# A change to a kernel

A Trainium2 kernel in raw Bass. Each change is traced through the code before it is run; then its result is given, and at the end why.

## The inputs

From the reference program:

~~~python
kernel_name = 'mk_audio_tower_d2_tok_audfeat1024_r4_b1efff'
~~~

The reference program's inputs, by name, type and shape:

~~~text
x: float32 [64, 1, 750]
L0_tok_w1: float32 [32, 1, 15]
L0_tok_b1: float32 [32]
L0_tok_w2: float32 [64, 32, 7]
L0_tok_b2: float32 [64]
L0_tok_w3: float32 [256, 64, 9]
L0_tok_b3: float32 [256]
L0_tok_w4: float32 [256, 8, 3]
L0_tok_b4: float32 [256]
L0_tok_w5: float32 [256, 256, 1]
L0_tok_b5: float32 [256]
L0_tok_rope_freqs: float32 [8]
L0_tok_norm_w: float32 [256]
L0_attn_w_qkv: float32 [768, 256]
L0_attn_b_qkv: float32 [768]
L0_attn_w_o: float32 [256, 256]
L0_attn_b_o: float32 [256]
L0_ffn_w1: float32 [1024, 256]
L0_ffn_conv_w: float32 [1024, 1, 3]
L0_ffn_conv_b: float32 [1024]
L0_ffn_w2: float32 [256, 1024]
L1_attn_Wq: float32 [256, 256]
L1_attn_bq: float32 [256]
L1_attn_Wk: float32 [256, 256]
L1_attn_bk: float32 [256]
L1_attn_Wv: float32 [256, 256]
L1_attn_bv: float32 [256]
L1_attn_Wo: float32 [256, 256]
L1_attn_bo: float32 [256]
L1_ffn_ln1_g: float32 [256]
L1_ffn_ln1_b: float32 [256]
L1_ffn_ln2_g: float32 [256]
L1_ffn_ln2_b: float32 [256]
L1_ffn_wq: float32 [256, 256]
L1_ffn_bq: float32 [256]
L1_ffn_wk: float32 [256, 256]
L1_ffn_bk: float32 [256]
L1_ffn_wv: float32 [256, 256]
L1_ffn_bv: float32 [256]
L1_ffn_wo: float32 [256, 256]
L1_ffn_bo: float32 [256]
L1_ffn_gate_w: float32 [256, 8]
L1_ffn_gate_b: float32 [8]
L1_ffn_w1: float32 [8, 256, 1024]
L1_ffn_b1: float32 [8, 1024]
L1_ffn_w2: float32 [8, 1024, 256]
L1_ffn_b2: float32 [8, 256]
~~~

## The kernel

This version passes the check below. Parts that the changes do not touch are left out, as marked.

~~~python
from contextlib import ExitStack
import numpy as np
import concourse.bass as bass
from concourse import mybir
F32 = mybir.dt.float32
BF16 = mybir.dt.bfloat16
ALU = mybir.AluOpType
ACT = mybir.ActivationFunctionType
AX = mybir.AxisListType
P = 128
B, L = 64, 750
T = 5
D = 256
KC = D // P
NT = 4
BT = B // NT
R = BT * T
N = B * T
C1, K1, S1 = 32, 15, 8
C2, K2, S2 = 64, 7, 4
K3, S3 = 9, 5
TM = P // C1
# ... lines 23 to 46 stand in the diff
        out[name] = (at, n)
        at += n
    return out, at
COL, NCOL = places(COLS)
ROW, NROW = places(ROWS)
CON, NCON = places(CONST)
def tower(nc, a, out):
    with ExitStack() as ctx:
        def sb(name, shape, dt=F32):
            return ctx.enter_context(nc.sbuf_tensor(name, shape, dt))
        sems = {}
        def S(name):
            if name not in sems:
                sems[name] = ctx.enter_context(nc.semaphore(name))
            return sems[name]
        ps = ctx.enter_context(nc.psum_tensor("ps", [P, 8, 512], F32))
        xw = sb("xw", [P, NG, B])
        w1 = sb("w1", [P, NJ, P])
        w2 = sb("w2", [P, 2, P])
# ... lines 66 to 79 stand in the diff
        eb2 = sb("eb2", [E, D])
        cols = sb("cols", [P, NCOL])
        rows = sb("rows", [R, NROW])
        con = sb("con", [P, NCON])
# ... lines 84 to 90 stand in the diff
        def row(name):
            at, n = ROW[name]
            return rows[:, at:at + n]
        def cst(name, p=slice(None)):
            at, n = CON[name]
            return con[p, at:at + n]
        ident = cst("ident")
        ARENA = max(78 * B, 2 * FG * N)
        arena = sb("arena", [P, ARENA])
        H1 = arena[:, 0:25 * B].rearrange("p (u b) -> p u b", b=B)
# ... lines 101 to 109 stand in the diff
        Y = sb("Y", [R, NT, D])
        Z = sb("Z", [R, NT, D])
# ... lines 112 to 122 stand in the diff
        bc = sb("bc", [P, N])
        diag = sb("diag", [R, NT, R])
        st = sb("st", [R, NT, 6])
        mv = sb("mv", [R, NT, 2])
        ve = sb("ve", [R, NT])
        sd = sb("sd", [R, NT])
        rs = sb("rs", [R, NT])
        rt = sb("rt", [R, NT])
# ... lines 131 to 139 stand in the diff
        wsum = sb("wsum", [P, 2])
        wsc = sb("wsc", [P, 2])
        wiv = sb("wiv", [P, 2])
        cwq = sb("cwq", [P, 24])
        lg = sb("lg", [R, NT, E])
        lm = sb("lm", [R, NT])
        oh = sb("oh", [R, NT, E])
        ohT = sb("ohT", [E, N])
        dmask = fq[0:R, 0:E * N].rearrange("p (e i n) -> p e i n", e=E, i=NT)
        mask = arena[:, 0:E * N].rearrange("p (e n) -> p e n", e=E)
# ... lines 150 to 156 stand in the diff
        def _(sp):
            def load(dst, name, sem):
                sp.dma_start(dst, a[name]).then_inc(S(sem), 16)
            load(xw[:], "xw", "ld_x")
            load(w1[:], "w1", "ld_x")
            load(cols[:], "cols", "ld_cols")
            load(con[:], "con", "ld_con")
            load(w2[:], "w2", "ld_w2")
            load(w3[:], "w3", "ld_w3")
            load(w4[:], "w4", "ld_w4")
# ... lines 167 to 177 stand in the diff
                if e >= RING:
                    sp.wait_ge(S("mid_used"), (e - RING + 1) * FG)
                sp.dma_start(ring1[:, e % RING], a["e1"][e]).then_inc(S(f"ld_e{e % RING}"), 16)
                sp.dma_start(ring2[:, e % RING], a["e2"][e]).then_inc(S(f"ld_e{e % RING}"), 16)
            o = out.rearrange("(i b) t d -> (b t) i d", i=NT)
            for i in range(NT):
                sp.wait_ge(S("out_ready"), i + 1)
                sp.dma_start(o[:, i, :], Y[:, i, :]).then_inc(S("stored"), 16)
            sp.wait_ge(S("stored"), 16 * NT)
        @block.gpsimd
        def _(pool):
            n = [0]
            def step(ins):
                n[0] += 1
                ins.then_inc(S("pool_steps"), 1)
            def settle():
                pool.wait_ge(S("pool_steps"), n[0])
            for dst, done in ((H1[:, 0, :], None), (H1[64:128, 24, :], "h1_zeros"), (H2[0:64, 0:4, :], None),
                              (H2[0:64, 28, :], None), (H2[64:128, 0:3, :], None),
                              (H2[64:128, 27:29, :], None), (H3[:, :, 0, :], None), (H3[:, :, 6, :], "h3_zeros")):
                step(nc.gpsimd.memset(dst, 0.0))
# ... lines 199 to 207 stand in the diff
                pool.wait_ge(S("w_scale"), w + 1)
                step(nc.gpsimd.tensor_scalar(src[:], src[:], wsc[:, w:w + 1], ROUND, ALU.mult, ALU.add))
                settle()
                step(nc.gpsimd.tensor_scalar(src[:], src[:], ROUND, 1.0, ALU.subtract, ALU.min))
# ... lines 212 to 214 left out
        def _(act):
            def copy_out(dst, src):
                return nc.scalar.activation(dst, src, ACT.Identity)
            act.wait_ge(S("angles"), 1)
            nc.scalar.activation(cs[:], ang[:], ACT.Sin).then_inc(S("sincos"), 1)
            act.wait_ge(S("ld_cols"), 16)
            act.wait_ge(S("h1_zeros"), 1)
            for j in range(NJ):
                act.wait_ge(S("conv1"), j + 1)
                src = ps[:, j, :].rearrange("p (g b) -> p g b", b=B)
                if j < NJ - 1:
                    nc.scalar.activation(H1[:, 1 + j:23 + j:3, :], src, ACT.Gelu,
                                         bias=col("b1")).then_inc(S("h1"), 1)
                else:
                    nc.scalar.activation(H1[:, 3:22:3, :], src[:, 0:7, :], ACT.Gelu, bias=col("b1"))
                    nc.scalar.activation(H1[0:64, 24, :], src[0:64, 7, :], ACT.Gelu,
                                         bias=col("b1", 0, slice(0, 64))).then_inc(S("h1"), 1)
            act.wait_ge(S("h3_zeros"), 1)
            for q in range(3):
                act.wait_ge(S("conv2"), q + 1)
                src = ps[:, 3 + q, :].rearrange("p (u b) -> p u b", b=B)
                nc.scalar.activation(H2[0:64, 4 + 8 * q:12 + 8 * q, :], src[0:64], ACT.Gelu,
                                     bias=col("b2", 0, slice(0, 64)))
                nc.scalar.activation(H2[64:128, 3 + 8 * q:11 + 8 * q, :], src[64:128], ACT.Gelu,
                                     bias=col("b2", 0, slice(64, 128))).then_inc(S("h2"), 1)
            for m in range(KC):
                act.wait_ge(S("conv3"), m + 1)
                nc.scalar.activation(H3[:, m, 1:6, :], ps[:, 6 + m, 0:N].rearrange("p (t b) -> p t b", b=B),
                                     ACT.Gelu, bias=col("b3", m)).then_inc(S("h3"), 1)
            for m in range(KC):
                act.wait_ge(S("conv4"), m + 1)
                nc.scalar.activation(H4[:, m, :].rearrange("p (b t) -> p t b", t=T),
                                     ps[:, m, 0:N].rearrange("p (t b) -> p t b", b=B),
                                     ACT.Gelu, bias=col("b4", m)).then_inc(S("h4"), 1)
# ... lines 249 to 252 left out
            act.wait_ge(S("ld_f1"), 16)
            nc.scalar.activation(f1q[:], f1[:], ACT.Abs, accum_out=wsum[:, 0:1])
            act.wait_ge(S("ld_f2"), 16)
# ... lines 256 to 262 stand in the diff
                nc.scalar.activation(sd[:], ve[:], ACT.Sqrt).then_inc(S(tag + "_root"), 1)
            def half_T(tag, affine=None):
                act.wait_ge(S(tag + "_turned"), 1)
                if affine:
                    nc.scalar.activation(ZT[:, 0, :], ps[:, 0, 0:N], ACT.Identity, bias=col(affine[1], 0),
                                         scale=col(affine[0], 0)).then_inc(S(tag + "_T"), 1)
                else:
                    copy_out(ZT[:, 0, :], ps[:, 0, 0:N]).then_inc(S(tag + "_T"), 1)
# ... lines 271 to 282 stand in the diff
            for g in range(FG):
                act.wait_ge(S("hid_scaled"), g + 1)
                nc.scalar.activation(hidc[:, g, :], hid[:, g, :], ACT.Identity, bias=col("cb", g),
                                     scale=cwq[:, 3 * g + 1:3 * g + 2]).then_inc(S("tap1"), 1)
# ... lines 287 to 323 stand in the diff
            copy_out(ohT[:], ps[0:E, 3, 0:N]).then_inc(S("oh_T"), 1)
            for e in range(0, E, 2):
                act.wait_ge(S("mask_bc"), e + 1)
                copy_out(mask[:, e, :], ps[:, 4 + e % 4, 0:N]).then_inc(S("mask_a"), 1)
            for u in range(E * FG):
# ... lines 329 to 331 left out
                nc.scalar.activation(mid[:, u % MID, :], ps[:, u % 4, 0:N], ACT.Relu,
                                     bias=col("eb1", u)).then_inc(S("mid_relu"), 1)
            act.wait_ge(S("moe"), 1)
            copy_out(yT[:, 0, :], ps[:, 6, 0:N]).then_inc(S("moe_T"), 1)
        @block.vector
        def _(dve):
            n = [0]
            def step(ins):
                n[0] += 1
                ins.then_inc(S("dve_steps"), 1)
            def settle():
                dve.wait_ge(S("dve_steps"), n[0])
# ... lines 344 to 351 stand in the diff
            settle()
            step(V_.tensor_scalar(trn[:, 0, :], ang[:, 0, :], 1.0 / (2 * PI), 0.25, ALU.mult, ALU.add))
            step(V_.tensor_scalar(trn[:, 1, :], ang[:, 1, :], 1.0 / (2 * PI), None, ALU.mult))
            settle()
            step(V_.tensor_scalar(trn[:], trn[:], ROUND, None, ALU.add))
            settle()
            step(V_.tensor_scalar(trn[:], trn[:], ROUND, None, ALU.subtract))
            settle()
            for c in TURN:
                step(V_.scalar_tensor_tensor(out=ang[:], in0=trn[:], scalar=-c, in1=ang[:],
                                             op0=ALU.mult, op1=ALU.add))
                settle()
# ... lines 364 to 373 stand in the diff
                V_.tensor_tensor(Y[:, 2 * h:2 * h + 2, :], ps[0:R, 2 + h, :].rearrange("p (i d) -> p i d", i=2),
                                 b5, ALU.add).then_inc(S("conv5_biased"), 1)
            dve.wait_ge(S("sincos"), 1)
            dve.wait_ge(S("h5"), 2)
            yv = Y[:].rearrange("p i (h k c) -> p (i h) k c", h=HB, c=2)
# ... lines 379 to 386 stand in the diff
            step(V_.tensor_tensor(zv[:, :, :, 1], yv[:, :, :, 0], sinb, ALU.mult))
            settle()
            step(V_.tensor_tensor(zv[:, :, :, 0], zv[:, :, :, 0], t0, ALU.subtract))
            V_.tensor_tensor(zv[:, :, :, 1], zv[:, :, :, 1], t1, ALU.add).then_inc(S("roped"), 1)
            def inverse_root(tag):
                dve.wait_ge(S(tag + "_root"), 1)
                step(V_.reciprocal(rs[:], sd[:]))
                settle()
                step(V_.tensor_tensor(rt[:], rs[:], rs[:], ALU.mult))
                settle()
                step(V_.tensor_tensor(rt[:], rt[:], ve[:], ALU.mult))
                settle()
                step(V_.tensor_scalar(rt[:], rt[:], -0.5, 1.5, ALU.mult, ALU.add))
# ... lines 400 to 407 left out
            V_.tensor_scalar(cwq[:], cols[:, COL["cw"][0]:COL["cw"][0] + 24], wiv[:, 0:1], None,
                             ALU.mult).then_inc(S("w_scale"), 2)
            dve.wait_ge(S("squares"), 1)
            V_.tensor_scalar(ve[:], ve[:], 1.0 / D, 1e-8, ALU.mult, ALU.add).then_inc(S("rms_var"), 1)
# ... lines 412 to 416 left out
            def layernorm(tag, bias=None, dst=Z):
# ... lines 418 to 423 left out
                V_.tensor_scalar(ve[:], mv[:, :, 1], 1e-5, None, ALU.add).then_inc(S(tag + "_var"), 1)
                dve.wait_ge(S(tag + "_var"), 1)
                inverse_root(tag)
                for i in range(NT):
                    V_.tensor_scalar(dst[:, i, :], X[:, i, :], mv[:, i, 0:1], rs[:, i:i + 1],
                                     ALU.subtract, ALU.mult).then_inc(S(tag + "_z"), 1)
                if bias:
                    dve.wait_ge(S(tag + "_z"), NT)
                    step(V_.tensor_tensor(X[:], X[:], row(bias).unsqueeze(1).to_broadcast([R, NT, D]), ALU.add))
                    settle()
            def half_T(tag, affine=None):
                dve.wait_ge(S(tag + "_turned"), 2)
                if affine:
                    V_.tensor_scalar(ZT[:, 1, :], ps[:, 1, 0:N], col(affine[0], 1), col(affine[1], 1),
# ... lines 438 to 470 stand in the diff
                step(V_.reciprocal(qs[:], amax[:]))
                step(V_.tensor_scalar(iv[:], amax[:], 1.0 / 127.0, None, ALU.mult))
                settle()
                step(V_.tensor_scalar(qs[:], qs[:], 127.0, None, ALU.mult))
                settle()
            def diagonal(sc, tag):
                V_.tensor_tensor(diag[:], ident[0:R, 0:R].unsqueeze(1).to_broadcast([R, NT, R]),
                                 sc[:].unsqueeze(2).to_broadcast([R, NT, R]), ALU.mult).then_inc(S(tag), 1)
            layernorm("ln1")
            dve.wait_ge(S("ln1_z"), NT)
            step(V_.tensor_reduce(amax[:], Z[:], AX.X, ALU.max, apply_absolute_value=True))
# ... lines 482 to 488 left out
            V_.tensor_scalar(Zq[:], Z[:], -128.0, None, ALU.max).then_inc(S("zq"), 1)
# ... lines 490 to 495 left out
            for g in range(FG):
                dve.wait_ge(S("ff1"), g + 1)
                V_.tensor_tensor(hid[:, g, :], ps[:, FFB[g], 0:N], bc[:], ALU.mult).then_inc(S("hid_scaled"), 1)
            dve.wait_ge(S("hid_scaled"), FG)
            for g in range(FG):
# ... lines 501 to 507 left out
                V_.scalar_tensor_tensor(out=dst[:, :, 0:T - 1], in0=src[:, :, 1:T],
                                        scalar=cwq[:, 3 * g + 2:3 * g + 3], in1=dst[:, :, 0:T - 1],
                                        op0=ALU.mult, op1=ALU.add).then_inc(S("conv_done"), 1)
# ... lines 511 to 522 left out
            for g in range(FG):
                step(V_.tensor_tensor(hid[:, g, :], hid[:, g, :], bc[:], ALU.mult))
            settle()
            step(V_.tensor_scalar(hid[:], hid[:], ROUND, None, ALU.add))
            settle()
            step(V_.tensor_scalar(hid[:], hid[:], ROUND, 127.0, ALU.subtract, ALU.min))
            settle()
            V_.tensor_scalar(hq[:], hid[:], -128.0, None, ALU.max).then_inc(S("hq"), 1)
            for i in range(NT):
                dve.wait_ge(S("ff2"), i // 2 + 1)
                step(V_.scalar_tensor_tensor(out=X[:, i, :], in0=ps[0:R, 2 + i // 2, (i % 2) * D:(i % 2 + 1) * D],
# ... lines 534 to 596 stand in the diff
            dve.wait_ge(S("logits"), 1)
            step(V_.tensor_tensor(lg[:], ps[0:R, 2, 0:NT * E].rearrange("p (i e) -> p i e", i=NT),
                                  row("gb").unsqueeze(1).to_broadcast([R, NT, E]), ALU.add))
            settle()
            step(V_.tensor_reduce(lm[:], lg[:], AX.X, ALU.max))
            settle()
            step(V_.tensor_tensor(lg[:], lg[:], lm[:].unsqueeze(2).to_broadcast([R, NT, E]), ALU.is_equal))
            settle()
            step(V_.tensor_tensor(lg[:], lg[:], cst("rank", slice(0, R)).unsqueeze(1).to_broadcast([R, NT, E]),
                                  ALU.mult))
            settle()
            step(V_.tensor_reduce(lm[:], lg[:], AX.X, ALU.max))
            settle()
            V_.tensor_tensor(oh[:], lg[:], lm[:].unsqueeze(2).to_broadcast([R, NT, E]),
                             ALU.is_equal).then_inc(S("onehot"), 1)
            dve.wait_ge(S("onehot"), 1)
            for e in range(E):
                V_.tensor_tensor(dmask[:, e], identb[0:R, 0:R].unsqueeze(1).to_broadcast([R, NT, R]),
                                 oh[:, :, e].unsqueeze(2).to_broadcast([R, NT, R]),
                                 ALU.mult).then_inc(S("mask_diag"), 1)
# ... lines 617 to 619 left out
            dve.wait_ge(S("mask_a"), E // 2)
            dve.wait_ge(S("mask_v"), E // 2)
            for u in range(E * FG):
                dve.wait_ge(S("mid_relu"), u + 1)
                V_.tensor_tensor(mid[:, u % MID, :], mid[:, u % MID, :], mask[:, u // FG, :],
                                 ALU.mult).then_inc(S("mid"), 1)
            dve.wait_ge(S("moe"), 2)
            V_.tensor_copy(yT[:, 1, :], ps[:, 7, 0:N]).then_inc(S("moe_T"), 1)
            for h in range(2):
                dve.wait_ge(S("moe_turned"), h + 1)
                V_.tensor_tensor(Y[:, 2 * h:2 * h + 2, :], ps[0:R, h, :].rearrange("p (i d) -> p i d", i=2),
                                 Y[:, 2 * h:2 * h + 2, :], ALU.add).then_inc(S("out_ready"), 2)
        @block.tensor
        def _(pe):
            mm = nc.tensor.matmul
            pe.wait_ge(S("ld_x"), 32)
            for j in range(NJ):
                mm(ps[:, j, :], w1[:, j, :], xw[:], start=True, stop=True).then_inc(S("conv1"), 1)
            pe.wait_ge(S("ld_w2"), 16)
            pe.wait_ge(S("h1"), NJ)
# ... lines 640 to 646 left out
            pe.wait_ge(S("h2"), 3)
# ... lines 648 to 660 left out
            def token_major(bank, lhs, rhs, sem, nk=KC):
                for i in range(NT):
                    for k in range(nk):
                        ins = mm(ps[0:R, bank + i // 2, (i % 2) * D:(i % 2 + 1) * D],
                                 lhs(k, i), rhs(k), start=(k == 0), stop=(k == nk - 1))
                    if i % 2:
                        ins.then_inc(S(sem), 1)
            def tile(x):
                return lambda k, i: x[:, k, i * R:(i + 1) * R]
            token_major(2, tile(H4), lambda k: w5[:, k, :], "conv5")
            pe.wait_ge(S("ones"), 1)
            pe.wait_ge(S("w_sums"), 1)
            mm(ps[:, 4, 0:2], ones[:], wsum[:], start=True, stop=True).then_inc(S("w_total"), 1)
            def turn(src, tag, wait):
                pe.wait_ge(S("ld_con"), 16)
                for k in range(KC):
                    for i in range(NT):
                        if k == 0:
                            pe.wait_ge(S(wait), i + 1)
# ... lines 680 to 723 stand in the diff
                    ins = nc.tensor.transpose(ps[:, k, :].bitcast(BF16)[:, i * R:(i + 1) * R],
                                              Zq[:, i, k * P:(k + 1) * P], identb[0:R, 0:R])
                ins.then_inc(S("zq_turned"), 1)
            pe.wait_ge(S("iv1_diag"), 1)
            mm(ps[:, 2, 0:N], ones[0:R, :], diag[:], start=True, stop=True).then_inc(S("iv1_bc"), 1)
            pe.wait_ge(S("zq_T"), 2)
            pe.wait_ge(S("w_ternary"), 2)
            for g in range(FG):
                if g >= 5:
                    pe.wait_ge(S("hid_scaled"), g - 4)
                for k in range(KC):
                    ins = mm(ps[:, FFB[g], 0:N], f1q[:, k * FF + g * P:k * FF + (g + 1) * P], ZqT[:, k, :],
# ... lines 736 to 738 left out
            for i in range(NT):
                ins = nc.tensor.transpose(ps[0:R, 0, i * P:(i + 1) * P], mx1[:, i * R:(i + 1) * R], ident)
            ins.then_inc(S("mx1_turned"), 1)
            pe.wait_ge(S("qs2_diag"), 1)
# ... lines 743 to 803 stand in the diff
            for i in range(NT):
                for k in range(KC):
                    ins = mm(ps[0:R, 2, i * E:(i + 1) * E], ZT[:, k, i * R:(i + 1) * R], gw[:, k, :],
# ... lines 807 to 809 left out
            for i in range(NT):
                ins = nc.tensor.transpose(ps[0:E, 3, i * R:(i + 1) * R], oh[:, i, :], ident[0:R, 0:R])
            ins.then_inc(S("oh_turned"), 1)
            for e in range(E):
# ... lines 814 to 816 left out
                mm(ps[:, 4 + e % 4, 0:N], onesb[0:R, :], dmask[:, e], start=True, stop=True).then_inc(S("mask_bc"), 1)
            pe.wait_ge(S("oh_T"), 1)
            pe.wait_ge(S("mask_a"), E // 2)
            pe.wait_ge(S("mask_v"), E // 2)
# ... lines 821 to 823 left out
            for u in range(E * FG + LAG):
                if u < E * FG:
                    e, g = u // FG, u % FG
                    if g == 0:
                        pe.wait_ge(S(f"ld_e{e % RING}"), 32 * (e // RING + 1))
# ... lines 829 to 852 left out
def _turned(w):
    o, i = w.shape
    return np.ascontiguousarray(w.T.reshape(i // P, P, o).transpose(1, 0, 2))
def _halves(v):
    return v.reshape(-1, P).T
def _layout(x):
# ... lines 859 to 870 left out
    for t in range(TM):
        for s in range(2):
            k = t + 4 * s - 1
            if k >= 0:
                w[t, :, s, :, :] = f["L0_tok_w2"][:, :, k].T[:, None, :]
    a["w2"] = w.reshape(P, 2, P)
    w = np.zeros((2, C2, 5, D), np.float32)
    for k in range(K3):
        w[k % 2, :, k // 2, :] = f["L0_tok_w3"][:, :, k].T
    a["w3"] = w.reshape(P, 5, D)
    w = np.zeros((P, KC, 3, P), np.float32)
    for g in range(D // 8):
        m, c = g // 16, (g % 16) * 8
# ... lines 884 to 898 stand in the diff
    a["eb2"] = f["L1_ffn_b2"]
# ... lines 900 to 926 stand in the diff
    return {k: np.ascontiguousarray(v) for k, v in a.items()}
def kernel(**inputs):
# ... lines 929 to 936 left out
    out = nc.dram_tensor("out", (B, T, D), F32, kind="ExternalOutput").ap()
# ... lines 938 to 940 left out
~~~

## The check

Each version is built for the chip and then run in the instruction-level simulator with its race detector on. The run must end, and the outputs must be finite and agree with the reference within bounds. A version can fail by a data race, a semaphore race, a deadlock, NaN or inf, wrong values, a read of memory that it has not written, or a refusal by the build. The simulator fills memory that was never written with NaN and refuses most reads of bytes that still belong to an earlier tile. The race detector takes semaphore waits and drains, with what follows from them, as order. Queue order serves between TensorE's matmuls and transposes, except in the row-tile case below; on another engine it does not order a compute instruction's write after an earlier compute instruction's read, whatever the distance. It also counts as data races, when nothing orders them, two engines on one PSUM bank and 32-partition quadrant, reads included; two matmuls from different row tiles of one tiling mode into one bank and quadrant; and two Pool instructions in which different Q7 cores both read or both write the same 16 partitions, the cores being counted from each operand's start partition. A wait on an engine's compute instruction covers its earlier compute instructions. Most reads of SBUF or PSUM bytes last written under another tensor's name are refused, padding included.

## Change 1, to the kernel above

~~~diff
--- before.py
+++ after.py
@@ -23,24 +23,24 @@
 NG, NJ = 8, 3
 WIN = NJ * TM * S1
 L1, L2 = 94, 24
-HA, DA = 8, 32
-HB, DB = 16, 16
+HA = 8
+HB = 16
+DB = D // HB
 FF = 1024
 FG = FF // P
 E = 8
-RING = 3
+RING = 4
 ROUND = 12582912.0
-BIG = 1e30
 PI = float(np.pi)
 TURN = [6.28125]
 TURN.append(float((np.float32(2 * np.pi - TURN[0]).view(np.uint32) & np.uint32(0xFFFFF000)).view(np.float32)))
 TURN.append(float(np.float32(2 * np.pi - TURN[0] - TURN[1])))
-COLS = [("b1", 1), ("b2", 1), ("b3", 2), ("b4", 2), ("bq0", 2), ("bk0", 2), ("cw", 24), ("cb", 8),
-        ("bq1", 2), ("bk1", 2), ("g1", 2), ("h1", 2), ("bq2", 2), ("bk2", 2), ("g2", 2), ("h2", 2),
+COLS = [("b1", 1), ("b2", 1), ("b3", 2), ("b4", 2), ("cw", 24), ("cb", 8),
+        ("g1", 2), ("h1", 2), ("g2", 2), ("h2", 2),
         ("eb1", 64)]
-ROWS = [("b5", D), ("nw", D), ("bv0", D), ("bo0", D), ("bv1", D), ("bo1", D), ("bv2", D), ("bo2", D),
+ROWS = [("b5", D), ("nw", D), ("bo0", D), ("bo1", D), ("bo2", D),
         ("gb", E), ("fr", 8)]
-CONST = [("ident", P), ("same", R), ("ohq", R), ("ohk", NT * R), ("par", 2), ("tpos", 1), ("rank", E)]
+CONST = [("ident", P), ("tpos", 1), ("rank", E)]
 def places(table):
     at, out = 0, {}
     for name, n in table:
@@ -66,14 +66,13 @@
         w3 = sb("w3", [P, 5, D])
         w4 = sb("w4", [P, KC, 3, P])
         w5 = sb("w5", [P, KC, D])
-        wqkv0 = sb("wqkv0", [P, KC, 3 * D])
-        wo0 = sb("wo0", [P, KC, D])
+        wqkv = [sb(f"wqkv{l}", [P, KC, 2, 3 * P]) for l in range(3)]
+        wo = [sb(f"wo{l}", [P, KC, D]) for l in range(3)]
+        bqkv = sb("bqkv", [P, 3, 3 * P])
         f1 = sb("f1", [P, KC * FF])
         f2 = sb("f2", [P, FG * D])
         fq = sb("fq", [P, 2 * KC * FF], BF16)
         f1q, f2q = fq[:, 0:KC * FF], fq[:, KC * FF:]
-        wA = sb("wA", [P, KC, 4 * D])
-        wB = sb("wB", [P, KC, 4 * D])
         gw = sb("gw", [P, KC, E])
         ring1 = sb("ring1", [P, RING, KC, FF])
         ring2 = sb("ring2", [P, RING, FG, D])
@@ -84,7 +83,6 @@
         identb = sb("identb", [P, P], BF16)
         ones = sb("ones", [P, P])
         onesb = sb("onesb", [P, P], BF16)
-        ohb = sb("ohb", [P, R + NT * R], BF16)
         def col(name, i=0, p=slice(None)):
             at = COL[name][0] + i
             return cols[p, at:at + 1]
@@ -101,9 +99,9 @@
         H2 = arena[:, 25 * B:54 * B].rearrange("p (u b) -> p u b", b=B)
         H3 = arena[:, 54 * B:68 * B].rearrange("p (m u b) -> p m u b", m=KC, b=B)
         H4 = arena[:, 68 * B:78 * B].rearrange("p (m n) -> p m n", m=KC)
-        SC = NT * NT * R
-        prob = [arena[0:R, i * SC:(i + 1) * SC] for i in range(2)]
-        probT = [arena[0:R, (2 + i) * SC:(3 + i) * SC] for i in range(2)]
+        prod = arena[:, 0:T * T * P].rearrange("p (i j f) -> p i j f", i=T, j=T)
+        ropet = arena[0:R, NT * D:2 * NT * D].rearrange("p (c h k) -> p c h k", c=2, k=8)
+        junk = arena[0:R, 0:NT * D].rearrange("p (i d) -> p i d", i=NT)
         hid = arena[:, 0:FG * N].rearrange("p (g n) -> p g n", g=FG)
         hidc = arena[:, FG * N:2 * FG * N].rearrange("p (g n) -> p g n", g=FG)
         X = sb("X", [R, NT, D])
@@ -112,11 +110,9 @@
         Zq = sb("Zq", [R, NT, D], BF16)
         ZT = sb("ZT", [P, KC, N])
         ZqT = sb("ZqT", [P, KC, N], BF16)
-        QT = sb("QT", [P, KC, N])
-        KT = sb("KT", [P, KC, 2, N])
-        V = sb("V", [R, NT, HB, DB + 1])
-        V0 = sb("V0", [R, NT, D])
-        O = sb("O", [R, NT, D])
+        QKV = sb("QKV", [P, T, 3, P])
+        SC = sb("SC", [P, T, T, 8])
+        smax = sb("smax", [P, T, 8])
         OT = sb("OT", [P, KC, N])
         hq = sb("hq", [P, FG, N], BF16)
         mx1 = sb("mx1", [P, N])
@@ -131,9 +127,6 @@
         amax = sb("amax", [R, NT])
         qs = sb("qs", [R, NT])
         iv = sb("iv", [R, NT])
-        smax = sb("smax", [R, HB])
-        rsum = sb("rsum", [R, 2, HB])
-        parb = sb("parb", [P, 2, KC, 2])
         ang = sb("ang", [R, 2, 8])
         trn = sb("trn", [R, 2, 8])
         cs = sb("cs", [R, 2, 8])
@@ -150,7 +143,6 @@
         MID = 4
         mid = arena[:, E * N:(E + MID) * N].rearrange("p (e n) -> p e n", e=MID)
         yT = arena[:, (E + MID) * N:(E + MID + KC) * N].rearrange("p (e n) -> p e n", e=KC)
-        bvv = [sb(f"bvv{li}", [R, 2 * HB, DB]) for li in range(2)]
         FFB = [3, 4, 5, 6, 7, 3, 4, 5]
         block = ctx.enter_context(nc.Block())
         @block.sync
@@ -167,11 +159,14 @@
             load(w5[:], "w5", "ld_w5")
             sp.dma_start(rows[:], a["rows"].partition_broadcast(R)).then_inc(S("ld_rows"), 16)
             load(f1[:], "f1", "ld_f1")
-            load(wqkv0[:], "wqkv0", "ld_qkv0")
-            load(wo0[:], "wo0", "ld_wo0")
+            for h in range(2):
+                sp.dma_start(bqkv[64 * h:64 * h + 64], a["bqkv"][h].partition_broadcast(64)).then_inc(S("ld_bqkv"), 16)
+            load(wqkv[0][:], "wqkv0", "ld_w0")
+            load(wo[0][:], "wo0", "ld_w0")
             load(f2[:], "f2", "ld_f2")
-            load(wA[:], "wA", "ld_wA")
-            load(wB[:], "wB", "ld_wB")
+            for l in (1, 2):
+                load(wqkv[l][:], f"wqkv{l}", f"ld_w{l}")
+                load(wo[l][:], f"wo{l}", f"ld_w{l}")
             load(gw[:], "gw", "ld_gw")
             load(eb2[:], "eb2", "ld_gw")
             for e in range(E):
@@ -199,9 +194,8 @@
                 settle()
                 if done:
                     pool.sem_inc(S(done), 1)
-            nc.gpsimd.memset(ones[:], 1.0)
-            nc.gpsimd.memset(onesb[:], 1.0)
-            step(nc.gpsimd.memset(V[:, :, :, DB:DB + 1], 1.0))
+            step(nc.gpsimd.memset(ones[:], 1.0))
+            step(nc.gpsimd.memset(onesb[:], 1.0))
             settle()
             pool.sem_inc(S("ones"), 1)
             for w, (src, dst) in enumerate(((f1, f1q), (f2, f2q))):
@@ -256,7 +250,7 @@
             nc.scalar.activation(f2q[:], f2[:], ACT.Abs, accum_out=wsum[:, 1:2]).then_inc(S("w_sums"), 1)
             act.wait_ge(S("roped"), 1)
             for i in range(NT):
-                ins = nc.scalar.activation(V0[:, i, :], Z[:, i, :], ACT.Square, accum_out=ve[:, i:i + 1])
+                ins = nc.scalar.activation(junk[:, i], Z[:, i, :], ACT.Square, accum_out=ve[:, i:i + 1])
             ins.then_inc(S("squares"), 1)
             def root(tag):
                 act.wait_ge(S(tag + "_var"), 1)
@@ -271,12 +265,11 @@
             root("rms")
             root("ln0")
             half_T("ln0")
-            for m in range(KC):
-                act.wait_ge(S("q0"), m + 1)
-                nc.scalar.activation(QT[:, m, :], ps[:, 2 + m, 0:N], ACT.Identity,
-                                     bias=col("bq0", m)).then_inc(S("q0_T"), 1)
-            act.wait_ge(S("out0"), 1)
-            copy_out(OT[:, 0, :], ps[:, 0, 0:N]).then_inc(S("out0_T"), 1)
+            def attended(l):
+                act.wait_ge(S("mixed"), 2 * l + 1)
+                copy_out(OT[:].rearrange("p h (b t) -> p t h b", t=T)[:, 0:4],
+                         ps[:, 5, :].rearrange("p (t h b) -> p t h b", t=4, h=2)).then_inc(S("mixed_T"), 1)
+            attended(0)
             root("ln1")
             act.wait_ge(S("zq_turned"), 1)
             copy_out(ZqT[:, 0, :], ps[:, 0, :].bitcast(BF16)[:, 0:N]).then_inc(S("zq_T"), 1)
@@ -287,37 +280,17 @@
             for g in range(FG):
                 act.wait_ge(S("conv_done"), g + 1)
                 nc.scalar.activation(hid[:, g, :], hidc[:, g, :], ACT.Silu).then_inc(S("silu"), 1)
-            def softmax_attention(tag):
-                for m in range(KC):
-                    act.wait_ge(S(tag + "_q"), m + 1)
-                    nc.scalar.activation(QT[:, m, :], ps[:, 2 + m, 0:N], ACT.Identity,
-                                         bias=col("bq" + tag[-1], m)).then_inc(S(tag + "_q_T"), 1)
-                def exps(i):
-                    act.wait_ge(S(tag + "_less"), i + 1)
-                    nc.scalar.activation(prob[i % 2], prob[i % 2], ACT.Exp,
-                                         scale=DB ** -0.5).then_inc(S(tag + "_exp"), 1)
-                def turned(i):
-                    act.wait_ge(S(tag + "_ptr"), i + 1)
-                    if i >= 2:
-                        act.wait_ge(S(tag + "_av"), i - 1)
-                    copy_out(probT[i % 2].rearrange("p (k n) -> p k n", k=4)[:, 0:3, :],
-                             ps[0:R, 4 * (i % 2):4 * (i % 2) + 3, 0:4 * R]).then_inc(S(tag + "_pT"), 1)
-                    copy_out(probT[i % 2].rearrange("p (k n) -> p k n", k=4)[:, 3, :],
-                             ps[0:R, 4 * (i % 2) + 3, 0:4 * R]).then_inc(S(tag + "_pT"), 1)
-                exps(0)
-                for i in range(NT):
-                    if i + 1 < NT:
-                        exps(i + 1)
-                    turned(i)
-                act.wait_ge(S(tag + "_oturned"), 1)
-                copy_out(OT[:, 0, :], ps[:, 0, 0:N]).then_inc(S(tag + "_o_T"), 1)
+            def softmax_attention(l):
+                act.wait_ge(S("less"), l)
+                nc.scalar.activation(SC[:], SC[:], ACT.Exp, scale=DB ** -0.5).then_inc(S("exp"), 1)
+                attended(l)
             root("ln2")
             half_T("ln2")
-            softmax_attention("att1")
+            softmax_attention(1)
             root("pre")
             root("ln3")
             half_T("ln3", ("g1", "h1"))
-            softmax_attention("att2")
+            softmax_attention(2)
             root("ln4")
             half_T("ln4", ("g2", "h2"))
             act.wait_ge(S("oh_turned"), 1)
@@ -344,8 +317,6 @@
             V_ = nc.vector
             dve.wait_ge(S("ld_con"), 16)
             V_.tensor_copy(identb[:], ident).then_inc(S("const_bf"), 1)
-            V_.tensor_copy(ohb[:, 0:R], cst("ohq")).then_inc(S("const_bf"), 1)
-            V_.tensor_copy(ohb[:, R:], cst("ohk")).then_inc(S("const_bf"), 1)
             dve.wait_ge(S("ld_rows"), 16)
             for s in range(2):
                 step(V_.tensor_scalar(ang[:, s, :], row("fr"), cst("tpos", slice(0, R)), None, ALU.mult))
@@ -364,10 +335,6 @@
             step(V_.tensor_scalar(ang[:, 0, :], ang[:, 0, :], PI / 2, None, ALU.add))
             settle()
             V_.tensor_scalar(ang[:], ang[:], 3.1415925, -3.1415925, ALU.min, ALU.max).then_inc(S("angles"), 1)
-            dve.wait_ge(S("ld_cols"), 16)
-            for li, nm in enumerate(("bk1", "bk2")):
-                for m in range(KC):
-                    step(V_.tensor_scalar(parb[:, li, m, :], cst("par"), col(nm, m), None, ALU.mult))
             b5 = row("b5").unsqueeze(1).to_broadcast([R, 2, D])
             for h in range(2):
                 dve.wait_ge(S("conv5"), h + 1)
@@ -379,8 +346,7 @@
             zv = Z[:].rearrange("p i (h k c) -> p (i h) k c", h=HB, c=2)
             cosb = cs[:, 0, :].unsqueeze(1).to_broadcast([R, NT * HB, 8])
             sinb = cs[:, 1, :].unsqueeze(1).to_broadcast([R, NT * HB, 8])
-            t0 = O[:].rearrange("p i d -> p (i d)")[:, 0:512].rearrange("p (h k) -> p h k", k=8)
-            t1 = O[:].rearrange("p i d -> p (i d)")[:, 512:1024].rearrange("p (h k) -> p h k", k=8)
+            t0, t1 = ropet[:, 0], ropet[:, 1]
             step(V_.tensor_tensor(t0, yv[:, :, :, 1], sinb, ALU.mult))
             step(V_.tensor_tensor(t1, yv[:, :, :, 1], cosb, ALU.mult))
             step(V_.tensor_tensor(zv[:, :, :, 0], yv[:, :, :, 0], cosb, ALU.mult))
@@ -438,33 +404,56 @@
                                      ALU.mult, ALU.add).then_inc(S(tag + "_T"), 1)
                 else:
                     V_.tensor_copy(ZT[:, 1, :], ps[:, 1, 0:N]).then_inc(S(tag + "_T"), 1)
-            def add_out(sem, banks, nxt):
+            def add_out(sem, before, banks):
                 for h in range(2):
-                    dve.wait_ge(S(sem), h + 1)
+                    dve.wait_ge(S(sem), before + h + 1)
                     step(V_.tensor_tensor(X[:, 2 * h:2 * h + 2, :],
                                           ps[0:R, banks + h, :].rearrange("p (i d) -> p i d", i=2),
                                           X[:, 2 * h:2 * h + 2, :], ALU.add))
                 settle()
             layernorm("ln0", "bo0")
             half_T("ln0")
-            for m in range(KC):
-                dve.wait_ge(S("k0"), m + 1)
-                V_.tensor_scalar(KT[:, m, 0, :], ps[:, 4 + m, 0:N], col("bk0", m), None,
-                                 ALU.add).then_inc(S("k0_T"), 1)
-            for h in range(2):
-                dve.wait_ge(S("v0"), h + 1)
-                V_.tensor_tensor(V0[:, 2 * h:2 * h + 2, :], ps[0:R, 6 + h, :].rearrange("p (i d) -> p i d", i=2),
-                                 row("bv0").unsqueeze(1).to_broadcast([R, 2, D]),
-                                 ALU.add).then_inc(S("v0_sb"), 1)
-            for c in range(2):
-                dve.wait_ge(S("s0"), c + 1)
-                V_.tensor_tensor(prob[c].rearrange("p (k u q) -> p k u q", k=4, u=4),
-                                 ps[0:R, 4 * c:4 * c + 4, 0:4 * R].rearrange("p k (u q) -> p k u q", u=4),
-                                 cst("same", slice(0, R)).unsqueeze(1).unsqueeze(1).to_broadcast([R, 4, 4, R]),
-                                 ALU.mult).then_inc(S("s0_sb"), 1)
-            dve.wait_ge(S("out0"), 2)
-            V_.tensor_copy(OT[:, 1, :], ps[:, 1, 0:N]).then_inc(S("out0_T"), 1)
-            add_out("o0", 2, None)
+            def attention(l, heads, bank_out):
+                hh = heads // 2
+                dh = D // heads
+                for t in range(T):
+                    dve.wait_ge(S("qkv"), T * l + t + 1)
+                    step(V_.tensor_tensor(QKV[:, t].rearrange("p c f -> p (c f)"), ps[:, t, 0:3 * P], bqkv[:, l, :],
+                                          ALU.add))
+                settle()
+                for i in range(T):
+                    step(V_.tensor_tensor(prod[:, i], QKV[:, i, 0:1, :].to_broadcast([P, T, P]),
+                                          QKV[:, :, 1, :], ALU.mult))
+                settle()
+                sc = SC[:, :, :, 0:hh]
+                scf = SC[:].rearrange("p i j h -> p (i j h)")[:, 0:T * T * hh]
+                scv = scf.rearrange("p (i j h) -> p i j h", i=T, j=T)
+                step(V_.tensor_reduce(scf, prod.rearrange("p i j f -> p (i j f)")
+                                      .rearrange("p (x d) -> p x d", d=dh), AX.X, ALU.add))
+                settle()
+                if l:
+                    step(V_.tensor_reduce(smax[:], scv.rearrange("p i j h -> p i h j"), AX.X, ALU.max))
+                    settle()
+                    V_.tensor_tensor(scv, scv, smax[:].unsqueeze(2).to_broadcast([P, T, T, hh]),
+                                     ALU.subtract).then_inc(S("less"), 1)
+                    dve.wait_ge(S("exp"), l)
+                    step(V_.tensor_reduce(smax[:], scv.rearrange("p i j h -> p i h j"), AX.X, ALU.add))
+                    settle()
+                    step(V_.reciprocal(smax[:], smax[:]))
+                    settle()
+                    step(V_.tensor_tensor(scv, scv, smax[:].unsqueeze(2).to_broadcast([P, T, T, hh]), ALU.mult))
+                    settle()
+                for i in range(T):
+                    V_.tensor_tensor(prod[:, i].rearrange("p j (h d) -> p j h d", h=hh),
+                                     QKV[:, :, 2, :].rearrange("p j (h d) -> p j h d", h=hh),
+                                     scv[:, i].unsqueeze(3).to_broadcast([P, T, hh, dh]),
+                                     ALU.mult).then_inc(S("weighted"), 1)
+                dve.wait_ge(S("mixed"), 2 * l + 2)
+                V_.tensor_copy(OT[:].rearrange("p h (b t) -> p h b t", t=T)[:, :, :, 4],
+                               ps[:, 6, 0:P].rearrange("p (h b) -> p h b", h=2)).then_inc(S("mixed_T"), 1)
+                add_out("projected", 2 * l, bank_out)
+            dve.wait_ge(S("ld_bqkv"), 32)
+            attention(0, HA, 0)
             def act_scale(tag):
                 step(V_.tensor_scalar(amax[:], amax[:], 1e-5, None, ALU.max))
                 settle()
@@ -534,63 +523,16 @@
                                              scalar=iv[:, i:i + 1], in1=X[:, i, :],
                                              op0=ALU.mult, op1=ALU.add))
             settle()
-            def softmax_attention(tag, li):
-                nm = "bk1" if li == 0 else "bk2"
-                for m in range(KC):
-                    dve.wait_ge(S(tag + "_k"), m + 1)
-                    for par in range(2):
-                        ins = V_.tensor_scalar(KT[:, m, par, :], ps[:, 4 + m, 0:N], con[:, CON["par"][0] + par:CON["par"][0] + par + 1],
-                                               parb[:, li, m, par:par + 1], ALU.mult, ALU.add)
-                    ins.then_inc(S(tag + "_k_T"), 1)
-                for h in range(2):
-                    dve.wait_ge(S(tag + "_v"), h + 1)
-                    V_.tensor_tensor(V[:, 2 * h:2 * h + 2, :, 0:DB].rearrange("p i h d -> p (i h) d"),
-                                     ps[0:R, 6 + h, :].rearrange("p (x d) -> p x d", d=DB),
-                                     bvv[li][:], ALU.add).then_inc(S(tag + "_v_sb"), 1)
-                def less_max(i):
-                    dve.wait_ge(S(tag + "_s"), i + 1)
-                    s = ps[0:R, 4 * (i % 2):4 * (i % 2) + 4, 0:4 * R].rearrange("p k (u n) -> p k u n", u=4)
-                    if i >= 1:
-                        dve.wait_ge(S(tag + "_less"), i)
-                    step(V_.tensor_reduce(smax[:].rearrange("p (k u) -> p k u", k=4), s, AX.X, ALU.max))
-                    settle()
-                    if i >= 2:
-                        dve.wait_ge(S(tag + "_ptr"), i - 1)
-                    V_.tensor_tensor(prob[i % 2].rearrange("p (k u n) -> p k u n", k=4, u=4), s,
-                                     smax[:].rearrange("p (k u) -> p k u", k=4).unsqueeze(3).to_broadcast([R, 4, 4, R]),
-                                     ALU.subtract).then_inc(S(tag + "_less"), 1)
-                def normalise(i):
-                    dve.wait_ge(S(tag + "_av"), i + 1)
-                    av = ps[0:R, 4 * (i % 2), 0:HB * (DB + 1)].rearrange("p (h d) -> p h d", h=HB)
-                    step(V_.reciprocal(rsum[:, i % 2, :], av[:, :, DB]))
-                    settle()
-                    V_.tensor_tensor(O[:, i, :].rearrange("p (h d) -> p h d", h=HB), av[:, :, 0:DB],
-                                     rsum[:, i % 2, :].unsqueeze(2).to_broadcast([R, HB, DB]),
-                                     ALU.mult).then_inc(S(tag + "_o"), 1)
-                less_max(0)
-                less_max(1)
-                for i in range(NT):
-                    normalise(i)
-                    if i + 2 < NT:
-                        less_max(i + 2)
-                dve.wait_ge(S(tag + "_oturned"), 2)
-                V_.tensor_copy(OT[:, 1, :], ps[:, 1, 0:N]).then_inc(S(tag + "_o_T"), 1)
-                add_out(tag + "_wo", 2, None)
-            for li in range(2):
-                for h in range(2):
-                    step(V_.tensor_copy(bvv[li][:].rearrange("p (i h) d -> p i (h d)", i=2)[:, h, :],
-                                        row("bv%d" % (li + 1))))
-            settle()
             layernorm("ln2", "bo1")
             half_T("ln2")
-            softmax_attention("att1", 0)
+            attention(1, HB, 0)
             step(V_.tensor_copy(Y[:], X[:]))
             settle()
             layernorm("pre", dst=X)
             dve.wait_ge(S("pre_z"), NT)
             layernorm("ln3", "bo2")
             half_T("ln3", ("g1", "h1"))
-            softmax_attention("att2", 1)
+            attention(2, HB, 0)
             step(V_.tensor_tensor(Y[:], Y[:], X[:], ALU.add))
             layernorm("ln4")
             half_T("ln4", ("g2", "h2"))
@@ -680,44 +622,27 @@
                         ins = nc.tensor.transpose(ps[:, k, i * R:(i + 1) * R], src[:, i, k * P:(k + 1) * P],
                                                   ident[0:R, 0:R])
                     ins.then_inc(S(tag), 1)
-            def project(w, at, bank, sem):
-                for m in range(KC):
+            turn(Z, "ln0_turned", "ln0_z")
+            def attention(l, ln):
+                pe.wait_ge(S(f"ld_w{l}"), 32)
+                pe.wait_ge(S(ln + "_T"), 2)
+                for t in range(T):
                     for k in range(KC):
-                        ins = mm(ps[:, bank + m, 0:N], w[:, k, at + m * P:at + (m + 1) * P], ZT[:, k, :],
-                                 start=(k == 0), stop=(k == 1))
-                    ins.then_inc(S(sem), 1)
-            turn(Z, "ln0_turned", "ln0_z")
-            pe.wait_ge(S("ld_qkv0"), 16)
-            pe.wait_ge(S("ln0_T"), 2)
-            project(wqkv0, 0, 2, "q0")
-            project(wqkv0, D, 4, "k0")
-            token_major(6, tile(ZT), lambda k: wqkv0[:, k, 2 * D:3 * D], "v0")
-            pe.wait_ge(S("q0_T"), 2)
-            pe.wait_ge(S("k0_T"), 2)
-            for c in range(2):
-                if c == 1:
-                    pe.wait_ge(S("v0_sb"), 2)
-                for ti in range(2):
-                    i = 2 * c + ti
-                    for m in range(KC):
-                        for h in range(4):
-                            ins = mm(ps[0:R, 4 * c + h, (2 * ti + m) * R:(2 * ti + m + 1) * R],
-                                     KT[32 * h:32 * h + 32, m, 0, i * R:(i + 1) * R],
-                                     QT[32 * h:32 * h + 32, m, i * R:(i + 1) * R], start=True, stop=True)
-                ins.then_inc(S("s0"), 1)
-            pe.wait_ge(S("s0_sb"), 2)
-            for m in range(KC):
-                for i in range(NT):
-                    for h in range(4):
-                        ins = mm(ps[32 * h:32 * h + 32, m, i * R:(i + 1) * R],
-                                 V0[:, i, (4 * m + h) * DA:(4 * m + h + 1) * DA],
-                                 prob[i // 2][:, (4 * h + 2 * (i % 2) + m) * R:(4 * h + 2 * (i % 2) + m + 1) * R],
-                                 start=True, stop=True)
-                ins.then_inc(S("out0"), 1)
-            pe.wait_ge(S("ld_wo0"), 16)
-            pe.wait_ge(S("out0_T"), 2)
-            token_major(2, tile(OT), lambda k: wo0[:, k, :], "o0")
-            pe.wait_ge(S("const_bf"), 3)
+                        for h in range(2):
+                            ins = mm(ps[64 * h:64 * h + 64, t, 0:3 * P], ZT[:, k, t:N:T], wqkv[l][:, k, h, :],
+                                     start=(k == 0), stop=(k == 1))
+                    ins.then_inc(S("qkv"), 1)
+                for i in range(T):
+                    pe.wait_ge(S("weighted"), T * l + i + 1)
+                    for j in range(T):
+                        ins = mm(ps[:, 5 + i // 4, (i % 4) * P:(i % 4 + 1) * P], prod[:, i, j, :], ident,
+                                 start=(j == 0), stop=(j == T - 1))
+                    if i >= 3:
+                        ins.then_inc(S("mixed"), 1)
+                pe.wait_ge(S("mixed_T"), 2 * l + 2)
+                token_major(0, tile(OT), lambda k: wo[l][:, k, :], "projected")
+            attention(0, "ln0")
+            pe.wait_ge(S("const_bf"), 1)
             pe.wait_ge(S("zq"), 1)
             for k in range(KC):
                 for i in range(NT):
@@ -743,61 +668,10 @@
             mm(ps[:, 1, 0:N], ones[0:R, :], diag[:], start=True, stop=True).then_inc(S("qs2_bc"), 1)
             pe.wait_ge(S("hq"), 1)
             token_major(2, tile(hq), lambda k: f2q[:, k * D:(k + 1) * D], "ff2", FG)
-            def softmax_attention(tag, ln, w):
-                turn(Z, ln + "_turned", ln + "_z")
-                pe.wait_ge(S(ln + "_T"), 2)
-                project(w, 0, 2, tag + "_q")
-                project(w, D, 4, tag + "_k")
-                token_major(6, tile(ZT), lambda k: w[:, k, 2 * D:3 * D], tag + "_v")
-                pe.wait_ge(S(tag + "_q_T"), 2)
-                pe.wait_ge(S(tag + "_k_T"), 2)
-                def scores(i):
-                    s = 4 * (i % 2)
-                    if i == 1:
-                        pe.wait_ge(S(tag + "_v_sb"), 2)
-                    if i >= 2:
-                        pe.wait_ge(S(tag + "_o"), i - 1)
-                    for h in range(4):
-                        r = slice(32 * h, 32 * h + BT)
-                        mm(ps[0:R, s + h, 0:4 * R], ohb[r, 0:R], ohb[r, R:R + 4 * R], start=True, stop=True)
-                    for m in range(KC):
-                        for h in range(4):
-                            r = slice(32 * h, 32 * h + 32)
-                            ins = mm(ps[0:R, s + h, 2 * m * R:2 * (m + 1) * R], QT[r, m, i * R:(i + 1) * R],
-                                     KT[r, m, :, i * R:(i + 1) * R], start=False, stop=True,
-                                     skip_group_check=True)
-                    ins.then_inc(S(tag + "_s"), 1)
-                def values(i):
-                    s = 4 * (i % 2)
-                    pe.wait_ge(S(tag + "_exp"), i + 1)
-                    for j in range(HB):
-                        ins = nc.tensor.transpose(ps[0:R, s + j // 4, (j % 4) * R:(j % 4 + 1) * R],
-                                                  prob[i % 2][:, j * R:(j + 1) * R], ident[0:R, 0:R])
-                    ins.then_inc(S(tag + "_ptr"), 1)
-                    pe.wait_ge(S(tag + "_pT"), 2 * (i + 1))
-                    for j in range(HB):
-                        h = 2 * (j // 4) + j % 2 + 8 * (j % 4 // 2)
-                        ins = mm(ps[0:R, s, h * (DB + 1):(h + 1) * (DB + 1)], probT[i % 2][:, j * R:(j + 1) * R],
-                                 V[:, i, h, :], start=True, stop=True)
-                    ins.then_inc(S(tag + "_av"), 1)
-                scores(0)
-                scores(1)
-                for i in range(NT):
-                    values(i)
-                    if i + 2 < NT:
-                        scores(i + 2)
-                pe.wait_ge(S(tag + "_o"), NT)
-                for k in range(KC):
-                    for i in range(NT):
-                        ins = nc.tensor.transpose(ps[:, k, i * R:(i + 1) * R], O[:, i, k * P:(k + 1) * P],
-                                                  ident[0:R, 0:R])
-                    ins.then_inc(S(tag + "_oturned"), 1)
-                pe.wait_ge(S(tag + "_o_T"), 2)
-                token_major(2, tile(OT), lambda k: w[:, k, 3 * D:4 * D], tag + "_wo")
-            pe.wait_ge(S("ld_wA"), 16)
-            softmax_attention("att1", "ln2", wA)
-            pe.wait_ge(S("ld_wB"), 16)
-            softmax_attention("att2", "ln3", wB)
+            turn(Z, "ln2_turned", "ln2_z")
+            attention(1, "ln2")
+            turn(Z, "ln3_turned", "ln3_z")
+            attention(2, "ln3")
             turn(Z, "ln4_turned", "ln4_z")
             pe.wait_ge(S("ld_gw"), 32)
             pe.wait_ge(S("ln4_T"), 2)
@@ -884,15 +758,19 @@
         w[c:c + 8, m, :, c:c + 8] = f["L0_tok_w4"][g * 8:g * 8 + 8].transpose(1, 2, 0)
     a["w4"] = w
     a["w5"] = _turned(f["L0_tok_w5"][:, :, 0])
-    by_head = np.arange(D).reshape(DA, HA).T.ravel()
-    qkv = np.concatenate([f["L0_attn_w_qkv"][s * D + by_head] for s in range(3)], 0)
-    bqkv = [f["L0_attn_b_qkv"][s * D + by_head] for s in range(3)]
-    a["wqkv0"] = _turned(qkv)
+    by_head = np.arange(D).reshape(D // HA, HA).T.ravel()
+    a0 = f["L0_attn_w_qkv"].reshape(3, D, D)[:, by_head]
+    b0 = f["L0_attn_b_qkv"].reshape(3, D)[:, by_head]
+    qkv = [a0, np.stack([f["L1_attn_W" + c] for c in "qkv"]), np.stack([f["L1_ffn_w" + c].T for c in "qkv"])]
+    bias = [b0, np.stack([f["L1_attn_b" + c] for c in "qkv"]), np.stack([f["L1_ffn_b" + c] for c in "qkv"])]
+    for l in range(3):
+        a[f"wqkv{l}"] = qkv[l].reshape(3, 2, P, KC, P).transpose(4, 3, 1, 0, 2).reshape(P, KC, 2, 3 * P)
+    a["bqkv"] = np.stack(bias).reshape(3, 3, 2, P).transpose(2, 0, 1, 3).reshape(2, 3, 3 * P)
     a["wo0"] = _turned(f["L0_attn_w_o"])
+    a["wo1"] = _turned(f["L1_attn_Wo"])
+    a["wo2"] = _turned(f["L1_ffn_wo"].T)
     a["f1"] = _turned(f["L0_ffn_w1"]).reshape(P, -1)
     a["f2"] = _turned(f["L0_ffn_w2"]).reshape(P, -1)
-    a["wA"] = np.concatenate([_turned(f["L1_attn_W" + c]) for c in "qkvo"], 2)
-    a["wB"] = np.concatenate([_turned(f["L1_ffn_w" + c].T) for c in "qkvo"], 2)
     a["gw"] = _turned(f["L1_ffn_gate_w"].T)
     a["e1"] = np.ascontiguousarray(f["L1_ffn_w1"].reshape(E, KC, P, FF).transpose(0, 2, 1, 3))
     a["e2"] = np.ascontiguousarray(f["L1_ffn_w2"].reshape(E, FG, P, D).transpose(0, 2, 1, 3))
@@ -900,27 +778,20 @@
     c = {
         "b1": np.tile(f["L0_tok_b1"], TM)[:, None], "b2": np.tile(f["L0_tok_b2"], 2)[:, None],
         "b3": _halves(f["L0_tok_b3"]), "b4": _halves(f["L0_tok_b4"]),
-        "bq0": _halves(bqkv[0]), "bk0": _halves(bqkv[1]),
         "cw": f["L0_ffn_conv_w"].reshape(FG, P, 3).transpose(1, 0, 2).reshape(P, 24),
         "cb": _halves(f["L0_ffn_conv_b"]),
-        "bq1": _halves(f["L1_attn_bq"]), "bk1": _halves(f["L1_attn_bk"]),
         "g1": _halves(f["L1_ffn_ln1_g"]), "h1": _halves(f["L1_ffn_ln1_b"]),
-        "bq2": _halves(f["L1_ffn_bq"]), "bk2": _halves(f["L1_ffn_bk"]),
         "g2": _halves(f["L1_ffn_ln2_g"]), "h2": _halves(f["L1_ffn_ln2_b"]),
         "eb1": _halves(f["L1_ffn_b1"]),
     }
     a["cols"] = np.concatenate([c[n] for n, _ in COLS], 1)
-    r = {"b5": f["L0_tok_b5"], "nw": f["L0_tok_norm_w"], "bv0": bqkv[2], "bo0": f["L0_attn_b_o"],
-         "bv1": f["L1_attn_bv"], "bo1": f["L1_attn_bo"], "bv2": f["L1_ffn_bv"], "bo2": f["L1_ffn_bo"],
+    r = {"b5": f["L0_tok_b5"], "nw": f["L0_tok_norm_w"], "bo0": f["L0_attn_b_o"],
+         "bo1": f["L1_attn_bo"], "bo2": f["L1_ffn_bo"],
          "gb": f["L1_ffn_gate_b"], "fr": f["L0_tok_rope_freqs"]}
     a["rows"] = np.concatenate([r[n] for n, _ in ROWS])
     p = np.arange(P)
-    q = np.arange(R)
     con = {
-        "ident": np.eye(P), "same": (p[:, None] // T == q[None] // T) * 1.0,
-        "ohq": (p[:, None] % 32 == q[None] // T) * 1.0,
-        "ohk": np.tile((p[:, None] % 32 != q[None] // T) * -BIG, (1, NT)),
-        "par": np.stack([(p // DB % 2 == 0), (p // DB % 2 == 1)], 1) * 1.0,
+        "ident": np.eye(P),
         "tpos": (p % T)[:, None] * 1.0, "rank": np.tile(E - np.arange(E), (P, 1)) * 1.0,
     }
     a["con"] = np.concatenate([con[n] for n, _ in CONST], 1).astype(np.float32)
~~~

### Trace

1. The hunks in order.
   - Constants: RING 3→4; DA and BIG go; the COLS, ROWS and CONST tables shrink.
   - Buffers: `wqkv`, `wo`, `bqkv`, `QKV`, `SC`, `smax` replace `wqkv0`, `wo0`, `wA`, `wB`, `QT`, `KT`, `V`, `V0`, `O`, `ohb`, `bvv`. `prod`, `ropet`, `junk` become arena views.
   - SP: semaphores `ld_bqkv`, `ld_w0..2`. Pool: the `ones` and `onesb` memsets become steps.
   - ACT: `junk`, `attended`, one exp per layer.
   - DVE: two bf16 constant copies and the `ld_cols` wait go; rope scratch moves; new `attention`; `add_out` takes a base count.
   - PE: new `attention` on banks 0-6; the `const_bf` wait becomes 1. Host: weights repacked.

2. Space, in bytes per partition. Weights: 24576 removed (6144+2048+2·8192), and 3·6144+3·2048 = 24576 added. Other additions: rings 16384, `bqkv` 4608, `QKV` 7680, `SC` 800, `smax` 160, in all 29632. Other removals: QT 2560, KT 5120, V 4352, V0 4096, O 4096, ohb 800, bvv 4096, rows 3072, con 1928, and about 270 of small ones, in all about 30390. The total falls slightly, so space is no new obstacle.

3. Ring. For e=4, SP waits `mid_used` ≥ (4-4+1)·8 = 8, then refills slot 0. PE waits `ld_e0` ≥ 32·(4//4+1) = 64. For e=7 they are 32 and `ld_e3` ≥ 64. Each slot's second pair is issued only after the first was consumed, so no partial counts mix. The consuming lines are partly left out.

4. Host layout. `qkv[l].reshape(3,2,P,KC,P).transpose(4,3,1,0,2)` gives [in, k, half, (s f)], which matches `wqkv[l][:, k, h, :]`. `bqkv` becomes [half, layer, (s f)], each half broadcast to 64 partitions. `by_head` with D//HA = 32 equals the old DA ordering, and `wo0` keeps its packing. Layers 1 and 2 keep natural order, as the old code had it.

5. PE projection. `ZT[:, k, t:N:T]` has 64 columns, column b·5+t, so output partition is 64h+b. For t=0 the order is (k0,h0), (k0,h1), (k1,h0), (k1,h1) in bank 0. Does the h1 `start` clear h0's bits? The Trainium skill's PSUM page makes the zero region the bank times the written quadrants: h0 owns quadrants 0-1, h1 owns 2-3. The groups are independent. All use K=128, hence one row tile. 384 columns fit a bank.

6. Were banks 0-6 free at layer 0? Banks 0 and 1 held the ln0 transposes, read before `ln0_T` reaches 2. Banks 2 and 3 held conv5, and bank 4 the weight sums; DVE handles both before ln0_z on its queue, with the sums' printed consumer partly left out. Banks 5 and 6 held conv results read by ACT before h2 and h3, which lead to h4's chain. PE's start is behind `ln0_T`.

7. DVE, layer 0. For t=0 it waits `qkv` ≥ 1, for t=4 ≥ 5; layer 2 ends at 15. Bank t is read while PE writes another bank. `ld_bqkv` ≥ 32 covers both bias halves. After `settle()`, prod[i] takes 640 elements each, 3200 ≤ 5120. The reduction has x = 25·hh: 100 of d=32 in layer 0, 200 of d=16 later. Its output `scf` has the same length, and `scv` views the same bytes contiguously.

8. No mask, scale or softmax in layer 0: the old path multiplied by `same` and nothing else, so per-batch raw scores are the same mathematics. Each partition now holds one batch item, which replaces the mask.

9. Softmax layers. `less` reaches l, ACT waits `less` ≥ l and exps all 200 elements with scale 16^-0.5, and DVE waits `exp` ≥ l. Could `smax` be overwritten while the subtract still reads it? The subtract raises `less`, and the sum is behind `exp`, so that is ordered. The in-place reciprocal and the multiply each have a settle.

10. Weighted values overwrite prod[i]. Its last DVE reader, the reduction, is settled. PE waits `weighted` ≥ 5l+i+1: 1 first, 5 at the end of layer 0, 15 at the last.

11. Mixing. lhsT is prod[:, i, j, :], rhs `ident`, giving out[f, (h b)] summed over j. Slots i=0..3 fill bank 5 at 128-column offsets; i=4 goes to bank 6. Each group closes before the next `start`, which clears bits and not data, so earlier slots survive. `mixed` rises after i=3 and i=4: ACT waits 2l+1 and reads bank 5 while PE may write bank 6; DVE waits 2l+2 and reads bank 6. No shared bank.

12. OT columns are b·5+t: ACT fills t=0..3, DVE t=4, disjoint bytes. PE waits `mixed_T` ≥ 2l+2, which needs both engines' increments for that layer, since neither can run ahead without the next `mixed`. `projected` gives two increments per layer, and `add_out` waits 2l+1 and 2l+2 on banks 0 and 1, whose QKV sums DVE had already read.

13. Reuse across layers. The next QKV, `scf` and prod writes follow `mixed` ≥ 2l+2, which is behind every `weighted` write and every PE read of prod. The write-after-read on DVE's own queue therefore has a semaphore path.

14. Arena early. `ropet` sits at elements 1024-2047, over H1 and H2 (0-3455). DVE has waited `conv5` ≥ 2, behind PE's reads of both. `junk` at 0-1023 is written by ACT after `roped`. Layer-0 prod overlaps both: DVE waited `squares`, which is behind `roped`, so the last read of t1 is ordered too.

15. Arena later. hid and hidc (0-5119) versus layer-1 prod: the `hq` conversion reads hid and raises `hq`; PE waits it before ff2; DVE waits `ff2`. The hidc readers were finished for the silu path, some lines of which are left out. Masks after layer 2 lie behind PE's onehot work.

16. Removed waits. `ld_cols` on DVE guarded parb, yet `cwq` still reads cols. Is that now unordered? ACT waits `ld_cols` ≥ 16 before the first Gelu, raises h1, PE waits `h1` ≥ NJ, and DVE waits `conv5` before `cwq`. The chain closes it. `const_bf` now gets exactly one increment, and PE waits 1.

17. Pool: `ones` and `onesb` are stepped and settled before `ones` is raised, so dropping the V memset loses no order.

18. Operand rules: new DVE inputs start at partition 0, with at most one from PSUM; patterns have at most three free dims, as existing ones do. Output start 64 with M=64 is a legal column tile.

19. Weighing: no certain fault appears. The riskiest new access is the interleaved pair of accumulation groups in one bank, closed by `ps[64 * h:64 * h + 64, t, 0:3 * P]` keeping them in separate quadrants. Next is the prod reuse, closed by `dve.wait_ge(S("mixed"), 2 * l + 2)`. A pass is the forecast; the remaining doubt is the left-out lines and the group check.

Verdict before the run: it passes the check (chance of passing: 83 in 100).

### Result

The version failed with a semaphore race.

~~~text
SemaphoreRace: SP (I-69) increments semaphore 103:ld_w2 from 16 to 32 and is not ordered after PE (I-1091)'s wait for it >= 16, which can be met by SP (I-56) (incremented it to 16) and also by this update: on hardware the wait may pass after either.
~~~

## Trying a fix

The message says that SP (I-69) raises `ld_w2` from 16 to 32 unordered with PE (I-1091)'s wait for 16, which I-56 should meet. `S(name)` returns one semaphore per name. `load(w2[:], "w2", "ld_w2")` uses that name for the conv2 weights, and change 1's loop loads with `f"ld_w{l}"`, which at l=2 is `ld_w2` again. Counting SP's DMAs from I-56, the thirteenth later one is `wqkv[2]`, I-69. The total becomes 48, so PE's early wait can be met by the wrong load, and layer 2's `pe.wait_ge(S(f"ld_w{l}"), 32)` can pass with `wo[2]` still in flight. A repair can give the attention weights names of their own. Renaming the whole family at SP and PE keeps the count of 32 per layer and leaves the conv loads alone; no other printed name collides.

~~~diff
--- before.py
+++ after.py
@@ -162,10 +162,10 @@
             for h in range(2):
                 sp.dma_start(bqkv[64 * h:64 * h + 64], a["bqkv"][h].partition_broadcast(64)).then_inc(S("ld_bqkv"), 16)
-            load(wqkv[0][:], "wqkv0", "ld_w0")
-            load(wo[0][:], "wo0", "ld_w0")
+            load(wqkv[0][:], "wqkv0", "ld_attn0")
+            load(wo[0][:], "wo0", "ld_attn0")
             load(f2[:], "f2", "ld_f2")
             for l in (1, 2):
-                load(wqkv[l][:], f"wqkv{l}", f"ld_w{l}")
-                load(wo[l][:], f"wo{l}", f"ld_w{l}")
+                load(wqkv[l][:], f"wqkv{l}", f"ld_attn{l}")
+                load(wo[l][:], f"wo{l}", f"ld_attn{l}")
             load(gw[:], "gw", "ld_gw")
             load(eb2[:], "eb2", "ld_gw")
@@ -625,5 +625,5 @@
             turn(Z, "ln0_turned", "ln0_z")
             def attention(l, ln):
-                pe.wait_ge(S(f"ld_w{l}"), 32)
+                pe.wait_ge(S(f"ld_attn{l}"), 32)
                 pe.wait_ge(S(ln + "_T"), 2)
                 for t in range(T):
~~~

`ld_w2` is then raised once, to 16, by the conv2 load alone, and each `ld_attn` semaphore is raised by exactly two loads to the 32 that PE awaits. One semaphore more is used, and no bytes or banks move. The remaining risk is a second fault that the race hid, in the interleaved accumulation groups of the projection or in a left-out line; the printed order of `prod`, `OT` and the banks holds, so a pass is likelier. Chance of passing: 85 in 100.

The patched version passed the check.

The pass confirms that separate names remove the race and that no second fault stood behind it in this check; the patched version was not run on a chip. The patch cures the fault and adds no wait, giving up nothing of the change. Renaming `ld_w0` and `ld_w1` was not needed for correctness, since only l=2 collided, but one pattern serves all three layers.

## Why change 1 failed

A wait for at least a count names no producer, so where all its increments are of one size, 16 here, every increment of that semaphore must be counted by the wait, or ordered after it or after the increments it counts. Before the change, the conv2 semaphore had a single load behind it.

A chip is exposed too. The Trainium skill's DMA page says completion is not FIFO per issuing engine, and that DMAs in flight sharing a semaphore can fill a count before the earlier data has landed. How often stale weights would be read was not measured.

The trace in hindsight. No step checked the new semaphore names against the old ones. Step 1 listed "semaphores `ld_bqkv`, `ld_w0..2`" as new, assuming without checking that all were fresh. The kernel above prints `load(w2[:], "w2", "ld_w2")`, and `S` with `if name not in sems` shows that a repeated name shares a semaphore. Putting l=2 into the new name and totalling its increments against both waits would have shown it.

Step 5 went through the PE projection without running `pe.wait_ge(S(f"ld_w{l}"), 32)` for l=2, and step 19's "no certain fault appears" rested on that gap.

Step 3 checked `ld_e` soundly for mixing counts, but that check was not applied to the attention loads.

To carry over. When a change adds semaphore names, from a loop index or otherwise, and the helper returns an existing semaphore for a repeated name, expand every name and search the whole kernel for it. For each wait on a shared name, check that every increment is counted by the wait, or ordered after it or after the increments it counts.
